# A change to a kernel

A Trainium2 kernel in raw Bass. Each change is traced through the code before it is run; then its result is given, and at the end why.

## The inputs

From the reference program:

~~~python
kernel_name = 'mk_decoder_postln_d1_seqx_r4_e0d5b6'
~~~

The reference program's inputs, by name, type and shape:

~~~text
x: float32 [2, 1024, 256]
ctx_1024: float32 [2, 77, 256]
mask_BxSxS2_ik1: int32 [2, 1024, 77]
L0_attn_Wq: float32 [256, 256]
L0_attn_Wk: float32 [256, 256]
L0_attn_Wv: float32 [256, 256]
L0_xattn_Wq: float32 [256, 256]
L0_xattn_bq: float32 [256]
L0_xattn_Wk: float32 [256, 256]
L0_xattn_bk: float32 [256]
L0_xattn_Wv: float32 [256, 256]
L0_xattn_bv: float32 [256]
L0_xattn_Wo: float32 [256, 256]
L0_xattn_bo: float32 [256]
L0_ffn_Wg: float32 [256, 8]
L0_ffn_bg: float32 [8]
L0_ffn_W1: float32 [8, 256, 512]
L0_ffn_b1: float32 [8, 512]
L0_ffn_W2: float32 [8, 512, 256]
L0_ffn_b2: float32 [8, 256]
L0_ffn_gamma: float32 [256]
L0_ffn_beta: float32 [256]
~~~

## The kernel

This version passes the check below. Parts that the changes do not touch are left out, as marked.

~~~python
from contextlib import ExitStack
import concourse.bass as bass
from concourse import mybir
ALU = mybir.AluOpType
ACT = mybir.ActivationFunctionType
AX_X = mybir.AxisListType.X
F32 = mybir.dt.float32
BF16 = mybir.dt.bfloat16
I32 = mybir.dt.int32
U32 = mybir.dt.uint32
P = 128
B, S, D = 2, 1024, 256
H, HD = 16, 16
SC = 77
NE, F = 8, 512
NT = B * S // P
C2 = D // P
TG = B * S // 512
# ... lines 19 to 21 left out
KT = S // P
UNITS = 2 * NGRP
STEPS = KT * GH
# ... lines 25 to 31 left out
FAR = 3
# ... lines 33 to 56 left out
HT = NT // 2
# ... lines 58 to 64 left out
FREE = 320
def build(nc, t):
    with ExitStack() as ctx:
# ... lines 68 to 71 left out
        bank = [ctx.enter_context(nc.psum_tensor(f"bank{i}", [P, 512], F32)) for i in range(4, 8)]
        quad = ctx.enter_context(nc.psum_tensor("quad", [P, 4, 512], F32))
        bank = [quad[:, i, :] for i in range(4)] + [b[:, :] for b in bank]
# ... lines 75 to 85 left out
        before = sb("before", [P, P])
# ... lines 87 to 111 left out
        spot = sb("spot", [P, HT, NE])
        ranked = sb("ranked", [P, HT + 1, NE])
        spots = sb("spots", [P, 2, HT, NE])
# ... lines 115 to 128 left out
        xbeta = [v[:, 0:HT * D].rearrange("p (n d) -> p n d", d=D) for v in xbeta]
# ... lines 130 to 143 left out
        v_all = sb1("v_all", [P, NGRP, KT, GH, VW])
# ... lines 145 to 190 left out
        yg = sb("yg", [P, HT, 2, D])
        loaded = {n: sem(n) for n in ("const_loaded", "soon_loaded", "late_loaded")}
        w_loaded = [sem(f"w_loaded{i}") for i in range(3)]
        xT_loaded = [sem(f"xT_loaded{i}") for i in range(TG)]
        qk_ready, hi_done, rest_done, mid_done, parts_done, low_done = map(sem, ("qk_ready", "hi_done", "rest_done", "mid_done", "parts_done", "low_done"))
        parts_stored = [sem(f"parts_stored{i}") for i in range(RING)]
        v_ready, v_done, v_zeroed = sem("v_ready"), sem("v_done"), sem("v_zeroed")
        ones_set = sem("ones_set")
        stack_loaded = [sem(f"stack_loaded{i}") for i in range(2)]
        max_ready, max_taken = sem("max_ready"), sem("max_taken")
        neg_hi, neg_parts, neg_turned, neg_rows = map(sem, ("neg_hi", "neg_parts", "neg_turned", "neg_rows"))
        neg_loaded = sem("neg_loaded")
        scores_ready, probs_ready, probs_used = map(sem, ("scores_ready", "probs_ready", "probs_used"))
        o_copied, o_turned, o_recip, o_normed = map(sem, ("o_copied", "o_turned", "o_recip", "o_normed"))
        out_stored = sem("out_stored")
        mask_step = sem("mask_step")
        cross_ready, k2_done, v2_done = sem("cross_ready"), sem("k2_done"), sem("v2_done")
        chain, root_wanted, root_done = map(sem, ("chain", "root_wanted", "root_done"))
        last_shifted, last_divided = sem("last_shifted"), sem("last_divided")
        x1_done, x1_turned, x1T_done, x1b_done = map(sem, ("x1_done", "x1_turned", "x1T_done", "x1b_done"))
        v2_placed, v2_zeroed = sem("v2_placed"), sem("v2_zeroed")
        q2_ready, q2_done = sem("q2_ready"), sem("q2_done")
        s2_ready, s2_taken, s2_max, s2_shifted, p2_exp = map(sem, ("s2_ready", "s2_taken", "s2_max", "s2_shifted", "p2_exp"))
        s2_summed, s2_recip, p2_done, p2_turned, pT_done = map(sem, ("s2_summed", "s2_recip", "p2_done", "p2_turned", "pT_done"))
        o2_ready, o2T_done = sem("o2_ready"), sem("o2T_done")
        y2_ready, y2_done = sem("y2_ready"), sem("y2_done")
        x2_done, x2_turned, x2T_done, xrow_done, xlow_done = map(sem, ("x2_done", "x2_turned", "x2T_done", "xrow_done", "xlow_done"))
        logits_ready, gap_done, gap_exp, stat_done, mom_done = map(sem, ("logits_ready", "gap_done", "gap_exp", "stat_done", "mom_done"))
        pool_chain, xb_done = sem("pool_chain"), sem("xb_done")
        last_done = sem("last_done")
        logits_taken, constants_set, constants_done = sem("logits_taken"), sem("constants_set"), sem("constants_done")
        w_fetched = [sem("w1_fetched"), sem("w2_fetched")]
        out_done = sem("out_done")
        w_split, w_loaded_all, b2_loaded = map(sem, ("w_split", "w_loaded_all", "b2_loaded"))
        w_stored = [sem("w1_stored"), sem("w2_stored")]
        zeros_set = sem("zeros_set")
        filled, scattered = [sem(f"filled{h}") for h in range(2)], [sem(f"scattered{h}") for h in range(2)]
        chosen_done, ranks_ready, ranks_taken, row_done, tab_done = map(sem, ("chosen_done", "ranks_ready", "ranks_taken", "row_done", "tab_done"))
        xb_loaded = [sem(f"xb_loaded{i}") for i in range(XB)]
        xb_turned, xbT_done = sem("xb_turned"), sem("xbT_done")
        h_ready, hid_done, hh_done, hl_done = map(sem, ("h_ready", "hid_done", "hh_done", "hl_done"))
        y_ready, y_done = sem("y_ready"), sem("y_done")
        ys_stored = [sem(f"ys_stored{i}") for i in range(YB)]
        yg_loaded = [sem(f"yg_loaded{i}") for i in range(HT // 2)]
        dest_done = sem("dest_done")
        mixed, normed = sem("mixed"), sem("normed")
        tile_loaded = [sem(f"tile_loaded{n}") for n in range(HT)]
        y_weighted, first_scaled, first_done = map(sem, ("y_weighted", "first_scaled", "first_done"))
        block = ctx.enter_context(nc.Block())
# ... lines 240 to 246 stand in the diff
        X2_BANK = (6, 6, 0)
        BLOCKS = 2 * HB
        MIX, FIRST, LAST = (HB + 6, HB + 12), (HB + 9, HB + 15), (HB + 12, HB + 18)
        FETCHED = HB + 9
        SPREAD1 = [5 + j // 2 if j < HT else 1 + j for j in range(2 * HT)]
        JOBS = [(g, w, half) for b in range(B) for half in range(2) for g in (2 * b, 2 * b + 1) for w in (0, 1)]
        QK_JOBS, V_JOBS, EARLY_JOBS = 4 * TG, 2 * TG, 8
        QK_BANK = [(4, 5, 0, 1)[n % 4] if n < EARLY_JOBS else 7 for n in range(QK_JOBS)]
        def job_of(u):
            n = EARLY_JOBS - 1 + u
            return n if EARLY_JOBS <= n < QK_JOBS else None
        V_BANK = [6 + m % 2 for m in range(V_JOBS)]
        def unit_slot(k):
            return (k // 2) % 2
        def await_outputs(eng, h):
            for i in range(YB):
                eng.wait_ge(ys_stored[i], 16 * len(range(i, (h + 1) * HB, YB)))
        def load_outputs(eng, h, i):
            src = ys[h][4 * P * i:4 * P * (i + 1), :].rearrange("(n p j) d -> p n (j d)", n=2, j=2)
            eng.dma_start(yg[:, 2 * i:2 * i + 2, :, :].rearrange("p n j d -> p n (j d)"), src).then_inc(yg_loaded[i], 16)
        def load_tile(eng, n):
            src = ys[1][2 * P * n:2 * P * (n + 1), :].rearrange("(p j) d -> p (j d)", j=2)
            eng.dma_start(yg[:, n, :, :].rearrange("p j d -> p (j d)"), src).then_inc(tile_loaded[n], 16)
        @block.sync
        def _(sp):
            sp.dma_start(w_in["wq"][:, :, :], t["wqT"].rearrange("(c p) n -> p c n", p=P)).then_inc(w_loaded[0], 16)
            def load_input(g):
                sp.dma_start(xT[:, :, g * 512:(g + 1) * 512],
                             t["xT"].rearrange("(c p) n -> p c n", p=P)[:, :, g * 512:(g + 1) * 512]).then_inc(xT_loaded[g], 16)
            for g in range(2):
                load_input(g)
                if g == 0:
                    for i, n in enumerate(("wk", "wv")):
                        sp.dma_start(w_in[n][:, :, :], t[n + "T"].rearrange("(c p) n -> p c n", p=P)).then_inc(w_loaded[i + 1], 16)
                    sp.dma_start(ident[:, :], t["ident"]).then_inc(loaded["const_loaded"], 16)
            def load_late():
                late = [(w_in[n][:, :, :], t[n].rearrange("(c p) n -> p c n", p=P)) for n in ("cwq", "cwo")]
                late += [(before[:, :], t["before"]), (b1[:, :, :], t["b1"].rearrange("e (c p) -> p e c", p=P)),
                         (maski, t["mask"].rearrange("(n p) s -> p n s", p=P)),
                         (xres[:, :, :], t["x"].rearrange("(n p) d -> p n d", p=P))]
                assert len(late) == LATE
                with nc.allow_non_contiguous_dma(reason="the small bias of the experts goes over the partitions"):
                    for dst, src in late:
                        sp.dma_start(dst, src).then_inc(loaded["late_loaded"], 16)
            def store_parts(n):
                g, w, half = JOBS[n]
                b, name = g // 2, "qk"[w]
                layout = {"q": "d (h j s) -> h j d s", "k": "d (j h s) -> h j d s"}[name]
                for part in range(3):
                    if part == 0:
                        sp.wait_ge(hi_done, n + 1)
                    elif part == 1:
                        sp.wait_ge(mid_done, n + 1)
                    elif n < 4:
# ... lines 301 to 336 left out
            def sp_unit(it, k, last):
# ... lines 338 to 340 left out
                if job_of(u) is not None:
# ... lines 342 to 356 left out
            def load_block(m):
                h, i = m // HB, m % HB
                if i == 0:
                    sp.wait_ge(scattered[h], 16 * 2 * HT)
# ... lines 361 to 378 left out
            for m in range(LEAD, BLOCKS):
                load_block(m)
                if m == FETCHED:
                    await_outputs(sp, 0)
                    for i in range(HT // 2):
# ... lines 384 to 388 left out
            for n in range(0, HT, 2):
# ... lines 390 to 393 left out
        def _(pe):
            def project(n, c):
                g, w, half = JOBS[n]
                if c == 0:
# ... lines 398 to 400 left out
                    elif 4 <= n < EARLY_JOBS:
# ... lines 402 to 406 left out
            def project_v(m, steps):
                g, pair = m // 2, m % 2
                if steps[0] == 0:
# ... lines 410 to 416 left out
                    elif m == 5:
# ... lines 418 to 450 left out
            def turn_negmax(u, k, first=False):
# ... lines 452 to 455 left out
                if u and job_of(u - 1) is not None:
# ... lines 457 to 466 left out
            def values(u, k, i):
                kt, j = i // 4, i % 4
                pe.wait_ge(probs_ready, u * STEPS + i + 3)
                pe.matmul(bank[6][32 * j:32 * j + VW, :], v_all[:, u // 2, kt, j, :], probs[:, i % PR, :],
                          start=(kt == 0), stop=(kt == KT - 1), skip_group_check=True).then_inc(probs_used, 1)
# ... lines 472 to 477 left out
                project_v(m, range(4))
            pe.wait_ge(rest_done, EARLY_JOBS)
            pe.wait_ge(ones_set, 3)
            pe.wait_ge(stack_loaded[0], 16 * LOADS)
            values_left = [(m, step) for m in range(4, V_JOBS) for step in range(4)]
            for p in range(16):
                max_pair(0, 0, p)
                if p in (1, 2):
                    project_k2(p - 1)
                elif p in (3, 4):
                    project_v2(p - 3)
                for m, step in values_left[:2 if 6 <= p < 12 else 1 if p >= 12 else 0]:
                    project_v(m, (step,))
                    values_left.remove((m, step))
            assert not values_left
            max_pair(1, 1, 0)
            turn_negmax(0, 0, first=True)
            for p in range(1, AHEAD0):
                max_pair(1, 1, p)
            pe.wait_ge(neg_loaded, 32)
            for i in range(3):
                scores(0, 0, i)
            def turn_x1(g):
                pe.wait_ge(x1_done, g * 4 + 4)
                if g == 0:
                    pe.wait_ge(loaded["late_loaded"], 16 * LATE)
                    pe.wait_ge(max_taken, UNITS * 16 + 2)
                elif g == 1:
                    pe.wait_ge(o_normed, UNITS + 1)
                elif g > 1:
                    pe.wait_ge(y2_done, g * 4 - 4)
                for c in range(C2):
                    for i in range(4):
                        tr = pe.transpose(bank[X1_BANK[g] + c][:, i * P:i * P + P], x1[:, i, c * P:c * P + P], ident[:, :])
                    tr.then_inc(x1_turned, 1)
            def project_q2(g, half):
                if half == 0:
                    pe.wait_ge(x1T_done, g * 2 + 2)
                for c in range(C2):
                    mm = pe.matmul(bank[Q2_BANK[g] + half], w_in["cwq"][:, c, half * P:half * P + P], x1T[:, c, :], start=(c == 0), stop=(c == C2 - 1))
                mm.then_inc(q2_ready, 1)
            def scores2(n, half):
                g, i = n // 4, n % 4
                if i == 0:
                    pe.wait_ge(q2_done, g * 2 + half + 1)
                if half == 0:
                    if n:
# ... lines 525 to 532 stand in the diff
                    mm = pe.matmul(bank[e][:, 0:4 * SC], q2T[:, half, i * P:i * P + P],
                                   kbd[:, g // 2, half, 4 * (e % 2):4 * (e % 2) + 4, :].rearrange("p h s -> p (h s)"),
                                   start=True, stop=True)
                if half == 1:
                    mm.then_inc(s2_ready, 1)
            def turn_probs(n, between):
                if n < NT - 2:
                    pe.wait_ge(p2_done, n + 1)
                else:
                    pe.wait_ge(last_divided, n - NT + 3)
                for j, chunks in enumerate(TURNS):
                    m = 3 * n + j
                    if m >= 2:
                        pe.wait_ge(pT_done, m - 1)
                    for k, (half, c) in enumerate(chunks):
                        flat = sc2[:, n % SR, half * HALF:(half + 1) * HALF, :].rearrange("p h s -> p (h s)")
                        tr = pe.transpose(bank[4 + m % 2][0:VROWS[c], k * P:k * P + P], flat[:, c * P:c * P + VROWS[c]], ident[:, :])
                    tr.then_inc(p2_turned, 1)
                    if j:
                        between(j - 1)
            def values2(g, half, queries=slice(0, 4 * P)):
                if half == 0:
                    pe.wait_ge(pT_done, 12 * g + 3 * (queries.stop // P))
                    pe.wait_ge(q2_done, min(2 * g + 4, 2 * TG))
                    if g:
                        pe.wait_ge(y2_done, 4 * g)
                        pe.wait_ge(x2T_done, min(2 * g, 2 * TG - 4))
                for c in range(VC):
                    mm = pe.matmul(bank[6 + half][:, queries], vbd[0:VROWS[c], g // 2, half, c, :], pT[0:VROWS[c], half, c, queries],
                                   start=(c == 0), stop=(c == VC - 1))
                if queries.stop == 4 * P:
                    mm.then_inc(o2_ready, 1)
            def project_o2(g):
                pe.wait_ge(o2T_done, g * 2 + 2)
                for i in range(4):
                    for c in range(C2):
                        mm = pe.matmul(bank[6 + i // 2][:, (i % 2) * D:(i % 2 + 1) * D], o2T[:, c, i * P:i * P + P], w_in["cwo"][:, c, :],
                                       start=(c == 0), stop=(c == C2 - 1))
                    mm.then_inc(y2_ready, 1)
            def turn_x2(g):
                pe.wait_ge(x2_done, g * 4 + 4)
                pe.wait_ge(q2_done, min(2 * g + 6, 2 * TG))
                if g == TG - 2:
                    pe.wait_ge(s2_taken, NT)
                for c in range(C2):
                    for i in range(4):
                        tr = pe.transpose(bank[X2_BANK[g] + c][:, i * P:i * P + P], xres[:, 4 * g + i, c * P:c * P + P], ident[:, :])
# ... lines 580 to 590 left out
            def logits2(g):
# ... lines 592 to 594 left out
                elif g:
                    pe.wait_ge(logits_taken, g)
                for i in range(4):
                    for c in range(C2):
                        mm = pe.matmul(LOGITS[g][:, i * NE:(i + 1) * NE], x2T[:, c, i * P:(i + 1) * P], wg[:, c, :],
                                       start=(c == 0), stop=(c == C2 - 1))
                mm.then_inc(logits_ready, 1)
            def rank(g):
                h = g // 2
                pe.wait_ge(chosen_done, g + 1)
                if h:
                    pe.wait_ge(logits_taken, TG)
                if g == 0:
                    pe.wait_ge(constants_done, 2)
                for i in range(4):
                    n = 4 * (g % 2) + i
                    pe.matmul(RANKS[h][:, n, :], before16[:, :], chosen[:, 4 * g + i, :], start=(n == 0), stop=True, skip_group_check=True)
                    later = chosen[:, 4 * g + i:4 * g + i + 1, :].to_broadcast([P, HT - n, NE])
                    mm = pe.matmul(RANKS[h][:, n + 1:HT + 1, :], ones16[:, :], later, start=(n == 0), stop=True, skip_group_check=True)
                mm.then_inc(ranks_ready, 1)
            pairs = [(1, p) for p in range(AHEAD, 16)] + [(2, p) for p in range(AHEAD - 1)]
            when = [pairs[2 * m:2 * m + 2] for m in range(KT)]
# ... lines 617 to 627 left out
            def unit(it, k, last):
                u = it * 4 + k
                def ahead(i):
                    if i < STEPS:
                        scores(u, k, i)
                    elif not (last and k == 3):
# ... lines 634 to 648 left out
                for m in range(KT):
# ... lines 650 to 663 left out
                    if m in (2, 3) and job_of(u) is not None:
# ... lines 665 to 667 left out
                    if last and k == 3:
                        if m == 0:
                            turn_x1(0)
                        elif m == 1:
# ... lines 672 to 674 left out
                        elif m in START2:
                            for half in range(2):
                                scores2(START2.index(m), half)
                heads(KT - 1)
# ... lines 679 to 688 left out
            for n in range(NT):
                g, i = n // 4, n % 4
                def next_scores(half):
                    if n + FAR < NT:
                        scores2(n + FAR, half)
# ... lines 694 to 697 left out
                elif i == 3 and g < TG - 1:
# ... lines 699 to 715 left out
                elif n in (NT - 3, NT - 1):
# ... lines 717 to 729 left out
            def hidden(m):
# ... lines 731 to 739 left out
                else:
                    pe.wait_ge(logits_taken, max(m + 1, 2))
# ... lines 742 to 765 left out
            for m in range(BLOCKS):
# ... lines 767 to 773 left out
                elif m == 2:
                    logits2(TG - 1)
                elif m == 4:
# ... lines 777 to 779 left out
        def _(dve):
# ... lines 781 to 832 left out
                return links[0]
            def link(ins):
                dve.wait_ge(chain, mark(ins))
            roots = [0]
            MEAN, VAR, RSTD, T0, T1, ROOT = range(6)
            def start_moments(lo, hi):
                row = [lnv[:, i, lo:hi] for i in range(8)]
                me, ve, mo, vo = (stats[:, lo:hi, i] for i in (1, 2, 4, 5))
                dve.tensor_tensor(row[T1], ve, vo, ALU.add).then_inc(chain, 1)
                dve.tensor_tensor(row[MEAN], me, mo, ALU.add).then_inc(chain, 1)
                links[0] += 2
                link(dve.tensor_tensor(row[T0], me, mo, ALU.subtract))
                dve.tensor_scalar(row[MEAN], row[MEAN], 0.5, None, ALU.mult).then_inc(chain, 1)
                dve.tensor_tensor(row[T0], row[T0], row[T0], ALU.mult).then_inc(chain, 1)
                links[0] += 2
                link(dve.tensor_scalar(row[T1], row[T1], 1.0 / D, EPS, ALU.mult, ALU.add))
                dve.scalar_tensor_tensor(row[VAR], row[T0], 0.25, row[T1], ALU.mult, ALU.add).then_inc(root_wanted, 1)
            def root_moments(lo, hi):
                row = [lnv[:, i, lo:hi] for i in range(8)]
                roots[0] += 1
                dve.wait_ge(root_done, roots[0])
                link(dve.tensor_tensor(row[T0], row[ROOT], row[ROOT], ALU.mult))
                link(dve.scalar_tensor_tensor(row[T0], row[T0], -0.5, row[VAR], ALU.mult, ALU.mult))
                link(dve.scalar_tensor_tensor(row[RSTD], row[T0], 1.5, row[ROOT], ALU.add, ALU.mult))
            def moments(lo, hi):
                start_moments(lo, hi)
                root_moments(lo, hi)
            def add_attention(tiles):
                marks = {}
                for n in list(tiles) + [None]:
                    if n is not None:
                        b, h, q = n // 8, n // 4 % 2, n % 4
                        xv = xres[:, n, :].rearrange("p (g f c) -> p g f c", g=2, f=2)
                        marks[n] = mark(dve.tensor_tensor(xv, xv, attn_v[:, b, h, q], ALU.add))
                    for m in [m for m in marks if n is None or m < n]:
                        dve.wait_ge(chain, marks.pop(m))
                        bn = dve.bn_stats(stats[:, m, :], xres[:, m, :])
                return bn
            attn_v = attn[:, :, :, :, :].rearrange("p (b g) (f h) q c -> p b h q g f c", b=B, h=2)
            def norm_tile(out, n, src=xres):
                return dve.tensor_scalar(out, src[:, bass.ds(n, 1), :].rearrange("p o d -> p (o d)"),
                                         lnv[:, MEAN, bass.ds(n, 1)], lnv[:, RSTD, bass.ds(n, 1)], ALU.subtract, ALU.mult)
            def norm_x1(g):
                if g:
                    dve.wait_ge(x1_turned, g * 2)
                    dve.wait_ge(x1b_done, 4 * g)
                for i in range(4):
# ... lines 880 to 886 stand in the diff
                dve.tensor_tensor(sc2[:, n % SR, :, :].rearrange("p (e h) s -> p e h s", e=4),
# ... lines 888 to 893 stand in the diff
                dve.wait_ge(p2_exp, n + 1)
                dve.tensor_reduce(sum2[:, n % SR, :], sc2[:, n % SR, :, :], AX_X, ALU.add).then_inc(s2_summed, 1)
                dve.wait_ge(s2_summed, n + 1)
                dve.reciprocal(inv2[:, n % SR, :], sum2[:, n % SR, :]).then_inc(s2_recip, 1)
            def over_heads(v):
                return v.rearrange("p (h o) -> p h o", o=1).to_broadcast([P, H, SC])
            def last_shift():
                n = NT - 1
                dve.wait_ge(s2_max, n + 1)
                sc = sc2[:, n % SR, :, :]
                dve.tensor_tensor(sc, sc, over_heads(max2[:, n % SR, :]), ALU.subtract).then_inc(last_shifted, 1)
            def last_divide(n):
                dve.wait_ge(s2_recip, n + 1)
                sc = sc2[:, n % SR, :, :]
                dve.tensor_tensor(sc, sc, over_heads(inv2[:, n % SR, :]), ALU.mult).then_inc(last_divided, 1)
            def residual2(g):
                dve.wait_ge(x1b_done, 4 * g + 4)
                for i in range(5):
                    n = 4 * g + i
                    if i < 4:
                        dve.wait_ge(y2_ready, (n | 1) + 1)
                        dve.tensor_tensor(xres[:, n, :], bank[6 + i // 2][:, (i % 2) * D:(i % 2 + 1) * D], xres[:, n, :], ALU.add).then_inc(y2_done, 1)
                    if i:
                        dve.wait_ge(y2_done, n)
                        bn = dve.bn_stats(stats[:, n - 1, :], xres[:, n - 1, :])
                return bn
            def norm_x2(g):
                for n in range(4 * g, 4 * g + 4):
                    dve.tensor_scalar(xres[:, n, :], xres[:, n, :], lnv[:, MEAN, n:n + 1], lnv[:, RSTD, n:n + 1],
                                      ALU.subtract, ALU.mult).then_inc(x2_done, 1)
            def top_two(g):
                tiles = slice(4 * g, 4 * g + 4)
                dve.wait_ge(logits_ready, g + 1)
                dve.tensor_tensor(logits[:, tiles, :], LOGITS[g].rearrange("p (n e) -> p n e", e=NE),
                                  bg[:, :].rearrange("p (o e) -> p o e", o=1).to_broadcast([P, 4, NE]), ALU.add).then_inc(logits_taken, 1)
                dve.wait_ge(logits_taken, g + 1)
                for n in range(4 * g, 4 * g + 4):
                    mx = dve.max(top[:, n, :], logits[:, n, :])
                link(mx)
                for n in range(4 * g, 4 * g + 4):
                    mx = dve.max_index(topi[:, n, :], top[:, n, :], logits[:, n, :])
                link(mx)
                link(dve.tensor_copy(topf[:, tiles, :], topi[:, tiles, :]))
                for j in range(2):
                    pk = dve.tensor_tensor(pick[:, j, tiles, :], iota[:, 0:NE].rearrange("p (o e) -> p o e", o=1).to_broadcast([P, 4, NE]),
                                           topf[:, tiles, j:j + 1].to_broadcast([P, 4, NE]), ALU.is_equal)
                link(pk)
                dve.tensor_tensor(chosen[:, tiles, :], pick[:, 0, tiles, :], pick[:, 1, tiles, :], ALU.add).then_inc(chosen_done, 1)
                dve.tensor_copy(tag[:, tiles, 0], slots[:, tiles])
                dve.tensor_copy(tag[:, tiles, 1], topf[:, tiles, 0])
            def place(h):
                tiles = slice(HT * h, HT * h + HT)
                count, ends, starts = (blocks[:, i, :] for i in range(3))
                total = ranked[:, HT, :]
# ... lines 948 to 956 left out
                link(dve.scalar_tensor_tensor(spot[:, :, :], starts.rearrange("p (o e) -> p o e", o=1).to_broadcast([P, HT, NE]), float(P),
                                              ranked[:, 0:HT, :], ALU.mult, ALU.add))
# ... lines 959 to 968 left out
            def weigh(h):
                tiles = slice(HT * h, HT * h + HT)
# ... lines 971 to 1000 left out
            def mix(g):
                h = g // 2
                for n in range(4 * g, 4 * g + 4):
                    if h:
                        dve.wait_ge(tile_loaded[n % HT], 16)
                    else:
                        dve.wait_ge(yg_loaded[n // 2], 16)
                    ins = dve.scalar_tensor_tensor(acc[:, n, :], yg[:, n % HT, 0, :], gw[:, n, 2:3], xres[:, n, :], ALU.mult, ALU.add)
                link(ins)
                for n in range(4 * g, 4 * g + 4):
                    ins = dve.scalar_tensor_tensor(acc[:, n, :], yg[:, n % HT, 1, :], gw[:, n, 3:4], acc[:, n, :], ALU.mult, ALU.add)
# ... lines 1012 to 1020 left out
            def unit(it, k, last):
                u = it * 4 + k
                job = job_of(u)
                if last and k == 3:
                    normalise(u - 1)
                else:
                    for p in range(AHEAD if u else AHEAD0, 16):
                        reduce_max(u + 1, k + 1, p)
                        if p == AHEAD + 2 and u:
                            normalise(u - 1)
                    negate(u + 1, k + 1)
                    if job is not None:
                        split_rest(job)
                if last and k == 2:
                    keep_negrows(u + 1, k + 1)
                elif not (last and k == 3):
                    for p in range(AHEAD):
                        reduce_max(u + 2, k + 2, p)
                        if p == 1:
                            keep_negrows(u + 1, k + 1)
                        elif p == 2 and job is not None:
                            split_mid(job)
                        elif p == 3 and job is not None:
                            split_low(job)
                if last and k == 3:
                    dve.wait_ge(o_normed, UNITS)
                    add_attention(range(KT, KT + 4))
                    dve.wait_ge(mask_step, MASK_STEPS)
                    take(0)
                    take(1)
                    sum_probs(0)
                    take(2)
                    norm_x1(1)
                    sum_probs(1)
                if last and k == 2:
                    dve.wait_ge(loaded["late_loaded"], 16 * LATE)
                    dve.wait_ge(v_done, V_JOBS)
                    dve.wait_ge(o_normed, 2 * KT // 2 + 1)
                    link(add_attention(range(KT)))
                    moments(0, KT)
                    norm_x1(0)
            for it in range(3):
                for k in range(4):
                    unit(it, k, False)
            for k in range(4):
                unit(3, k, True)
            normalise(UNITS - 1)
            for n in range(NT):
                g, i = n // 4, n % 4
                if n == 0:
# ... lines 1071 to 1108 stand in the diff
            norm_x2(TG - 2)
            top_two(TG - 2)
            bn = residual2(TG - 1)
            link(bn)
            start_moments(NT - 4, NT)
            def group_stats(k, g):
                dve.wait_ge(mixed if k == 0 else normed, g + 1)
                for n in range(4 * g, 4 * g + 4):
                    dve.bn_stats(stats[:, n, :], acc[:, n, :]).then_inc(stat_done, 1)
                dve.wait_ge(stat_done, 4 * ORDER.index((k, g)) + 4)
                start_moments(4 * g, 4 * g + 4)
            def first_norm(g):
                root_moments(4 * g, 4 * g + 4)
                dve.wait_ge(xb_done, g + 1)
                tiles = range(4 * g, 4 * g + 4)
                for n in tiles:
                    ins = dve.scalar_tensor_tensor(acc[:, n, :], acc[:, n, :], lnv[:, MEAN, n:n + 1], rows["gamma"][:, :], ALU.subtract, ALU.mult)
                link(ins)
                for n in tiles:
                    ins = dve.scalar_tensor_tensor(acc[:, n, :], acc[:, n, :], lnv[:, RSTD, n:n + 1], xbeta[n // HT][:, n % HT, :], ALU.mult, ALU.add)
                ins.then_inc(normed, 1)
            def last_moments(g):
                lo, hi = 4 * g, 4 * g + 4
                root_moments(lo, hi)
                dve.scalar_tensor_tensor(lnv[:, 6, lo:hi], lnv[:, MEAN, lo:hi], -1.0, lnv[:, RSTD, lo:hi], ALU.mult, ALU.mult).then_inc(mom_done, 1)
            def last_norm(g):
                root_moments(4 * g, 4 * g + 4)
                for n in range(4 * g, 4 * g + 4):
                    dve.tensor_scalar(acc[:, n, :], acc[:, n, :], lnv[:, MEAN, n:n + 1], lnv[:, RSTD, n:n + 1],
                                      ALU.subtract, ALU.mult).then_inc(last_done, 1)
            for m in range(BLOCKS):
                send_rows(m)
                split_hidden(m)
                if m:
                    keep_y(m - 1)
                if m == 0:
                    root_moments(NT - 4, NT)
                    norm_x2(TG - 1)
                    weigh(0)
                elif m == 1:
                    low_x2(TG - 2)
                elif m == 2:
                    low_x2(TG - 1)
                elif m == 3:
                    top_two(TG - 1)
                elif m == 5:
                    place(1)
                elif m == 7:
# ... lines 1157 to 1173 left out
            def scale_first(g):
                lo, hi = 4 * g, 4 * g + 4
                root_moments(lo, hi)
# ... lines 1177 to 1201 left out
        def _(act):
# ... lines 1203 to 1207 left out
            def keep_values(m):
                act.wait_ge(v_ready, m + 1)
                g, pair = m // 2, m % 2
                for i in range(2):
                    tile = 4 * g + 2 * pair + i
                    b, kt = tile // KT, tile % KT
# ... lines 1214 to 1304 left out
            def unit(it, k, last):
                u = it * 4 + k
                for i in range(2, STEPS):
                    exps(u, k, i)
                    if i == 18 and job_of(u) is not None:
                        high(job_of(u))
                    if last and k == 3:
                        if i == 5:
                            keep_x1T(0)
                        elif i == 9:
                            keep_q2(0)
                        elif i == 4 * START2[1] + 5:
                            exp2(0)
                        elif i == 4 * START2[2] + 5:
# ... lines 1319 to 1332 left out
            for n in range(NT):
# ... lines 1334 to 1339 left out
                if n + FAR - 1 < NT:
                    exp2(n + FAR - 1)
# ... lines 1342 to 1360 left out
            def exp_gap(h):
                act.wait_ge(gap_done, h + 1)
                act.activation(gw[:, HT * h:HT * h + HT, 1], gw[:, HT * h:HT * h + HT, 0], ACT.Exp).then_inc(gap_exp, 1)
# ... lines 1364 to 1374 left out
            for m in range(BLOCKS):
# ... lines 1376 to 1380 left out
                elif m == 6:
# ... lines 1382 to 1387 left out
            for n in range(1, HT, 2):
                load_tile(act, n)
            for n in range(NT - 4, NT):
                act.wait_ge(tile_loaded[n % HT], 16)
                for j in range(2):
                    act.activation(yg[:, n % HT, j, :], yg[:, n % HT, j, :], ACT.Copy, scale=gw[:, n, 2 + j:3 + j]).then_inc(y_weighted, 1)
# ... lines 1394 to 1402 left out
        def _(pool):
# ... lines 1404 to 1467 left out
                pool.wait_ge(w_split, 2 * m + 2)
                pool.dma_start(dst[:, e, :], two[:, :, :].rearrange("p h n -> p (h n)")).then_inc(w_stored[k], 16)
            pool.wait_ge(v_done, V_JOBS)
            pool.wait_ge(qk_ready, QK_JOBS)
            pool.wait_ge(zeros_set, 1)
            for k in range(2):
                fetch_weights(0, k)
            for e in range(NE):
                fill_sorted(e // FILLS, e % FILLS)
                for k in range(2):
                    split_weights(e, k)
                    if e + 1 < NE:
                        fetch_weights(e + 1, k)
            for h in range(2):
                pool.wait_ge(filled[h], 16 * FILLS)
            def root(k, lo, hi):
                pool.wait_ge(root_wanted, k)
                pool.tensor_tensor(lnv[:, 5, lo:hi], lnv[:, 1, lo:hi], power[:, lo:hi], ALU.pow).then_inc(root_done, 1)
            def add_bias2(n):
                pool.wait_ge(x1_done, n // 4 * 4 + 4)
                pool.tensor_tensor(xres[:, n, :], x1[:, n % 4, :], rows["cbo"][:, :], ALU.add).then_inc(x1b_done, 1)
            def scatter(n, j):
                h = n // HT
                pool.wait_ge(row_done, h + 1)
                pool.wait_ge(xlow_done, n + 1)
                pool.indirect_dma_start(xs[h], bass.IndirectOffsetOnAxis(ap=rowof[:, j, n:n + 1], axis=0), xsend[:, n, :], None).then_inc(scattered[h], 16)
            def over_heads(v):
                return v.rearrange("p (h o) -> p h o", o=1).to_broadcast([P, H, SC])
            def shift(n):
                pool.wait_ge(s2_max, n + 1)
                sc = sc2[:, n % SR, :, :]
                pool.tensor_tensor(sc, sc, over_heads(max2[:, n % SR, :]), ALU.subtract).then_inc(s2_shifted, 1)
            def divide(n):
                pool.wait_ge(s2_recip, n + 1)
                sc = sc2[:, n % SR, :, :]
                pool.tensor_tensor(sc, sc, over_heads(inv2[:, n % SR, :]), ALU.mult).then_inc(p2_done, 1)
            root(1, 0, KT)
            for n in range(4):
                add_bias2(n)
            shift(0)
            shift(1)
            divide(0)
            shift(2)
            divide(1)
            for n in range(NT - 3):
                g, i = n // 4, n % 4
# ... lines 1514 to 1528 stand in the diff
                    shift(n + FAR)
                if i in (1, 2) and g < TG - 1:
                    add_bias2(4 * g + 2 + 2 * i)
# ... lines 1532 to 1538 stand in the diff
                h = m // HB
                pool.wait_ge(y_done, m + 1)
                pool.indirect_dma_start(ys[h], bass.IndirectOffsetOnAxis(ap=dest[:, m % XB:m % XB + 1], axis=0), ysb[:, m % YB, :], None, bounds_check=2 * S - 1, oob_is_err=False).then_inc(ys_stored[m % YB], 16)
            def add_beta(g):
                pool.wait_ge(x2_done, 4 * g + 4)
                pool.wait_ge(s2_ready, NT)
                pool.wait_ge(o2_ready, 2 * TG)
                own = slice(4 * (g % 2), 4 * (g % 2) + 4)
                pool.tensor_tensor(xbeta[g // 2][:, own, :], xres[:, 4 * g:4 * g + 4, :],
                                   rows["beta"][:, :].rearrange("p (o d) -> p o d", o=1).to_broadcast([P, 4, D]), ALU.add).then_inc(xb_done, 1)
            root(6, NT - 4, NT)
            for m in range(BLOCKS):
                send_block(m)
                for j, at in enumerate(SPREAD1):
                    if at == m:
                        pool.wait_ge(h_ready, m + 4)
                        scatter(HT + j // 2, j % 2)
                if m in (HB - 3, HB - 1, HB + 1, HB + 3):
                    add_beta((m - (HB - 3)) // 2)
                for g in range(2):
                    for k, at in enumerate((MIX, FIRST)):
                        if m == at[g] + 1:
                            root(7 + ORDER.index((k, g)), 4 * g, 4 * g + 4)
            for k, g in ORDER[4:]:
                root(7 + ORDER.index((k, g)), 4 * g, 4 * g + 4)
def kernel(**inputs):
    import numpy as np
    import concourse.bacc as bacc
    from concourse.bass_utils import run_bass_kernel_spmd as run
    x = np.ascontiguousarray(inputs["x"]).reshape(B * S, D)
    def a(name):
        return np.ascontiguousarray(inputs[name])
    arrays = {
        "ctxT": np.ascontiguousarray(a("ctx_1024").reshape(B * SC, D).T), "mask": a("mask_BxSxS2_ik1").reshape(B * S, SC),
        "cwq": a("L0_xattn_Wq"), "cwk": a("L0_xattn_Wk"), "cwv": a("L0_xattn_Wv"), "cwo": a("L0_xattn_Wo"),
        "cbq": a("L0_xattn_bq"), "cbk": a("L0_xattn_bk"), "cbv": a("L0_xattn_bv"), "cbo": a("L0_xattn_bo"),
        "wg": a("L0_ffn_Wg"), "bg": a("L0_ffn_bg"), "w1": a("L0_ffn_W1"), "b1": a("L0_ffn_b1"),
        "w2": a("L0_ffn_W2"), "b2": a("L0_ffn_b2"), "gamma": a("L0_ffn_gamma"), "beta": a("L0_ffn_beta"),
        "x": x, "xT": np.ascontiguousarray(x.T),
        "wqT": np.ascontiguousarray(np.asarray(inputs["L0_attn_Wq"]).T),
        "wkT": np.ascontiguousarray(np.asarray(inputs["L0_attn_Wk"]).T),
        "wvT": np.ascontiguousarray(np.asarray(inputs["L0_attn_Wv"]).T),
        "ident": np.eye(P, dtype=np.float32),
        "block8": np.repeat(np.eye(8, dtype=np.float32), HD, axis=0),
        "iota": np.tile(np.arange(HB, dtype=np.float32), (P, 1)),
        "slots": np.arange(NT * P, dtype=np.float32).reshape(NT, P).T % S * 2,
        "before": np.triu(np.ones((P, P), np.float32), 1),
# ... lines 1586 to 1592 left out
~~~

## The check

Each version is built for the chip and then run in the instruction-level simulator with its race detector on. The run must end, and the outputs must be finite and agree with the reference within bounds. A version can fail by a data race, a semaphore race, a deadlock, NaN or inf, wrong values, a read of memory that it has not written, or a refusal by the build. The simulator fills memory that was never written with NaN and refuses most reads of bytes that still belong to an earlier tile.

## Change 1, to the kernel above

~~~diff
--- before.py
+++ after.py
@@ -240,7 +240,7 @@
         ORDER = [(0, 0), (1, 0), (0, 1), (1, 1), (0, 2), (0, 3), (1, 2), (1, 3)]
         X1_BANK, Q2_BANK = [0, 6, 6, 6], [2, 6, 6, 6]
         START2 = (2, 3, 5)
-        LOGITS = [bank[i][:, c:c + 4 * NE] for i, c in ((0, FREE), (0, FREE), (2, 0), (3, 0))]
+        LOGITS = [bank[i][:, c:c + 4 * NE] for i, c in ((2, FREE), (2, FREE), (2, 0), (3, 0))]
         RANKS = [bank[3][:, c:c + (HT + 1) * NE].rearrange("p (n e) -> p n e", e=NE) for c in (FREE, 128)]
         Y_BANK = (6, 7)
         SCORED = (9, 13)
@@ -525,8 +525,8 @@
                         pe.wait_ge(s2_taken, n)
                     if n in SCORED:
                         logits2(SCORED.index(n))
-                    elif n - 1 in SCORED:
-                        pe.wait_ge(logits_taken, SCORED.index(n - 1) + 1)
+                elif n in SCORED:
+                    pe.wait_ge(logits_taken, SCORED.index(n) + 1)
                 if n == NT - 2 and half == 1:
                     pe.wait_ge(ranks_taken, 1)
                 for e in (2 * half, 2 * half + 1):
@@ -880,7 +880,7 @@
                     n = g * 4 + i
                     dve.tensor_scalar(x1[:, i, :], xres[:, n, :], lnv[:, MEAN, n:n + 1], lnv[:, RSTD, n:n + 1],
                                       ALU.subtract, ALU.mult).then_inc(x1_done, 1)
-            def take(n):
+            def take(n, between=None):
                 dve.wait_ge(s2_ready, n + 1)
                 if n >= SR:
                     dve.wait_ge(p2_turned, 3 * (n - SR) + 3)
@@ -888,6 +888,8 @@
                                   quad[:, :, 0:4 * SC].rearrange("p e (h s) -> p e h s", s=SC),
                                   cap[:, n:n + 1, :].rearrange("p o (u s) -> p o u s", u=1).to_broadcast([P, 4, 4, SC]),
                                   ALU.min).then_inc(s2_taken, 1)
+                if between is not None:
+                    between()
                 dve.wait_ge(s2_taken, n + 1)
                 dve.tensor_reduce(max2[:, n % SR, :], sc2[:, n % SR, :, :], AX_X, ALU.max).then_inc(s2_max, 1)
             def sum_probs(n):
@@ -1071,38 +1073,41 @@
                     dve.wait_ge(o_normed, UNITS + 1)
                     add_attention((KT + 4, KT + 5))
                 if i == 1:
+                    if 0 < g < TG - 1:
+                        norm_x2(g - 1)
                     sum_probs(n + 1)
-                    if 0 < g < TG - 1:
-                        root_moments(4 * g - 4, 4 * g)
-                        norm_x2(g - 1)
                     if g == TG - 1:
                         last_divide(n + 1)
                     sum_probs(n + 2)
                     if g == TG - 1:
                         last_divide(n + 2)
-                elif i in (0, 3) and 1 < n + 1 < NT:
+                elif i == 3 and g < TG - 1 or i == 0 and 0 < g < TG - 1:
                     sum_probs(n + 1)
+                    if n == NT - 5:
+                        sum_probs(n + 2)
                 if i == 0 and g:
                     bn = residual2(g - 1)
                     link(bn)
                     start_moments(4 * g - 4, 4 * g)
+                if n == 3:
+                    root_moments(KT, NT)
+                    norm_x1(2)
                 if i == 3 and g == 1:
                     norm_x1(3)
                 if n == NT - 5:
                     place(0)
-                if n + FAR < NT:
+                if n + FAR in SCORED:
+                    top_two(SCORED.index(n + FAR))
+                if i == 0 and 0 < g < TG - 1:
+                    take(n + FAR, lambda: root_moments(4 * g - 4, 4 * g))
+                elif n + FAR < NT:
                     take(n + FAR)
                 if n + FAR == NT - 1:
                     last_shift()
-                if n + FAR in SCORED:
-                    top_two(SCORED.index(n + FAR))
                 if n == 2:
                     bn = add_attention((KT + 6, KT + 7))
                     link(bn)
                     start_moments(KT, NT)
-                elif n == 3:
-                    root_moments(KT, NT)
-                    norm_x1(2)
                 if i == 2 and 0 < g < TG - 1:
                     low_x2(g - 1)
             root_moments(NT - 8, NT - 4)
@@ -1514,15 +1519,15 @@
                 if i == 1:
                     divide(n + 1)
                     divide(n + 2)
-                elif i in (0, 3) and n:
+                elif i == 3 or i == 0 and 0 < g < TG - 1:
                     divide(n + 1)
                 if n == NT - 5:
-                    for k in range(2):
-                        for j in range(2):
-                            scatter(k, j)
+                    divide(n + 2)
+                    for j in range(2):
+                        scatter(0, j)
                 elif n == NT - 4:
                     for j in range(2):
-                        scatter(2, j)
+                        scatter(1, j)
                 if i == 0 and g:
                     root(2 + g, 4 * g - 4, 4 * g)
                 if n + FAR < NT - 1:
@@ -1532,7 +1537,7 @@
                     add_bias2(4 * g + 3 + 2 * i)
                 if n == 2:
                     root(2, KT, NT)
-            for k in range(3, HT):
+            for k in range(2, HT):
                 for j in range(2):
                     scatter(k, j)
             def send_block(m):
~~~

### Trace

1. Hunks in order.
 - LOGITS[0], LOGITS[1]: bank 0 to bank 2, columns 320..351.
 - scores2: the `logits_taken` wait moves from `scores2(n+1, 0)` to `scores2(n, 1)`, for n = 9 and 13.
 - take: optional `between` callback after the read of `quad`.
 - DVE loop: norm_x2, root_moments, sum_probs and norm_x1(2) move; top_two now stands before take(n + FAR).
 - Pool loop: divide(13) moves to n = 11; scatters become tile 0 at n = 11, tile 1 at n = 12, and tiles 2..7 after the loop.

2. Logits in bank 2: can score matmuls meet the DVE read? `scores2(9, 0)` waits for `s2_taken` 9, so take(8) has finished reading bank 2. logits2(0) then writes bank 2, columns 320..351. Half 0 writes banks 0 and 1 only. Half 1 now waits `logits_taken` 1 before writing banks 2 and 3. The score's `start=True` clears has_written bits over bank 2 (the Trainium skill, PSUM page), but the logits are complete and already read by then. n = 13 repeats this with index 1. The inner access closes on the `elif n in SCORED` wait.

3. Does that new wait deadlock? take(9) needs `s2_ready` 10, which follows `scores2(9, 1)`, which needs `logits_taken` 1. DVE at n = 6 now runs top_two(0) before take(9), and top_two needs only `logits_ready` 1 from half 0. No cycle; n = 10 with 13 is the same.

4. sum_probs coverage. Before the loop: 0, 1. n=1: 2, 3. n=3: 4. n=4: 5. n=5: 6, 7. n=7: 8. n=8: 9. n=9: 10, 11. n=11: 12, 13. n=13: 14, 15. Each appears once and in order, so the counts `n + 1` hold. sum_probs(13) at n=11 needs exp2(13), which ACT issues in its n=11 trip; its shift(13) comes from Pool at n=10 after take(13). Pool divides: 0, 1 first, then 2, 3; 4; 5; 6, 7; 8; 9; 10, 11; 12, 13. That makes 14 increments of `p2_done`, and tiles 14 and 15 go through `last_divided`.

5. Moments. At n=4 DVE runs residual2(0), start_moments(0, 4), then take(7) with root_moments inside. Pool at n=4 runs divide(5), root(3), then shift(7). root(3) comes before shift(7), so the `root_done` 3 wait is met without needing max of tile 7. norm_x2(0) at n=5 follows RSTD, which `link` has closed. n=8 repeats with root 4; root 5 is at n=12, read after the loop. At n=3 root_moments(KT, NT) takes root 2, issued by Pool at the end of its n=2 trip. norm_x1(2) needs `x1_turned` 4 and `x1b_done` 8. add_bias2(6) and (7) are in Pool's trips n=1 and 2, and the turn of group 1 must precede scores2(4), whose take(4) is already past. Closed.

6. Scatters. At n=11 Pool does divide(13) before waiting for `row_done` 1, and place(0) on DVE at n=11 follows sum_probs(13). shift(14) follows place(0) and take(14). Tiles 0..7 are each sent twice: 0 at n=11, 1 at n=12, 2..7 afterwards. The total is unchanged.

7. What did the old order of take and top_two protect? Another user of bank 3 is `RANKS[0]`: columns 320..391, 9 × 8 columns. rank(0) and rank(1) write it after `pe.wait_ge(chosen_done, g + 1)`. For h = 0 the only further wait printed is `constants_done`. take(13) reads all four banks of `quad`, bank 3 included, columns 0..307. Formerly `chosen_done` 2 was raised by top_two(1), issued after take(13) and after its own `s2_taken` 14 wait; rank(1) therefore implied that the read of bank 3 had finished. Now `chosen_done` 2 precedes take(13).

8. Can PE's place for rank restore the order? The call of rank is in left-out lines, but its place is bounded by printed ones. `scores2(14, 1)` waits `ranks_taken` 1, so place(0)'s input, rank(1), must be issued before it. On the other side, in the original kernel `chosen_done` 2 came after take(13), which needs scores2(13, 1), so rank(1) is issued after scores2(13, 1), inside turn_probs(10). What remains is the tail of trip 10, or trip 11 up to `scores2(14, 1)`.

9. In that window the only printed wait for `s2_taken` 14 is in `scores2(14, 0)`. turn_probs itself calls no rank, and the printed body of next_scores calls only scores2. A rank call in the main trip after turn_probs(10), or before turn_probs(11), has no `s2_taken` 14 behind it. A call after scores2(14, 1) would have hung the passing kernel. A rank call after scores2(14, 0) would be ordered; the four lines 694 to 697 must also hold the turn_probs call and an `if` with its body for the printed `elif`, which leaves little room for it there.

10. Run it: PE finishes scores2(13, 1) and raises `s2_ready` 14. DVE is in top_two(1), raises `chosen_done` 2, issues two small tag copies, then take(13), a read of 4 × 308 columns. PE sees `chosen_done` 2 and starts eight matmuls into bank 3. The columns are disjoint, but the PSUM page of the Trainium skill says that a TensorE write and a VectorE read in one bank and quadrant collide whatever the columns, without arbitration. Nothing orders the pair: `s2_ready` covers the scores, not the ranks. rank(0), needing only `chosen_done` 1, lies in the same window, since a score matmul with `start=True` between it and rank(1) would clear its bits; it is equally unordered with take(13).

11. Weighing. The logits move, sums, roots and scatters close. The displaced order between take(13) and rank(1) in bank 3 does not close on any printed wait, and the windows lie almost on top of each other. The call site is unprinted, which keeps some doubt. The forecast is a PSUM bank conflict between the rank matmuls and DVE's read of the scores.

Verdict before the run: it fails with a data race (chance of passing: 27 in 100).

### Result

The version passed the check. It also gave the right result on a Trainium2 chip.

## Why change 1 passed

A near version failed with a data race:

~~~text
PsumBankConflict: PSUM bank conflict (core 0): DVE READ(quad) and the earlier PE WRITE(quad) both use PSUM bank 4, partitions 0-31, and nothing orders them: the earlier instruction is PE instruction #1863 and engine DVE is only synchronized with PE instructions through #1862.
Prior Instruction I-3868 :  PE Matmult out=[dt.float32@quad_set:[[2048, 128], [1, 308]]] in=[dt.float32@kbd_set+1232:[[2464, 128], [1, 308]], dt.float32@q2T_set+128:[[1024, 128], [1, 128]]] start_tensor_calc=True stop_tensor_calc=True tile_size=(128, 128) tile_position=(0, 0) 
[cut]
~~~

From that version to this one:

~~~diff
--- before.py
+++ after.py
@@ -241,5 +241,5 @@
         X1_BANK, Q2_BANK = [0, 6, 6, 6], [2, 6, 6, 6]
         START2 = (2, 3, 5)
-        LOGITS = [bank[i][:, c:c + 4 * NE] for i, c in ((0, FREE), (0, FREE), (2, 0), (3, 0))]
+        LOGITS = [bank[i][:, c:c + 4 * NE] for i, c in ((2, FREE), (2, FREE), (2, 0), (3, 0))]
         RANKS = [bank[3][:, c:c + (HT + 1) * NE].rearrange("p (n e) -> p n e", e=NE) for c in (FREE, 128)]
         Y_BANK = (6, 7)
@@ -526,6 +526,6 @@
                     if n in SCORED:
                         logits2(SCORED.index(n))
-                    elif n - 1 in SCORED:
-                        pe.wait_ge(logits_taken, SCORED.index(n - 1) + 1)
+                elif n in SCORED:
+                    pe.wait_ge(logits_taken, SCORED.index(n) + 1)
                 if n == NT - 2 and half == 1:
                     pe.wait_ge(ranks_taken, 1)
@@ -1082,5 +1082,5 @@
                     if g == TG - 1:
                         last_divide(n + 2)
-                elif i == 3 or i == 0 and 0 < g < TG - 1:
+                elif i == 3 and g < TG - 1 or i == 0 and 0 < g < TG - 1:
                     sum_probs(n + 1)
                     if n == NT - 5:
~~~

The easiest place to break was the gate logits' PSUM bank. `logits2(0)` is issued inside `scores2(9, 0)`, and `top_two(0)` reads `LOGITS[0]` on DVE before `take(9)`.

In the near version the logits sit in bank 0, which half 0 of the scores also writes, right after the logits. The only wait on `logits_taken` in `scores2` stood at `n - 1 in SCORED`, one tile later. With `top_two` moved ahead of `take`, DVE reads `quad` bank 0 (PSUM bank 4 in the message's numbering) after synchronizing only through PE #1862, while score matmul #1863, `kbd_set+1232` with 308 columns into `quad_set` offset 0, is unordered with the read. The offsets give `g // 2` = 1, half 0, `e` = 0 and `i` = 1, so tile 9 or 13. `take` of that tile waits for `s2_ready` behind both halves, so the unordered read is that of `top_two`, against the first half-0 score matmul.

This version puts the logits in bank 2, which half 0 (banks 0 and 1) does not touch, and `pe.wait_ge(logits_taken, SCORED.index(n) + 1)` holds half 1 until DVE has read them. No cycle: `top_two` needs only `logits_ready`, raised before that wait. The third differing line is not part of this fault: it keeps `sum_probs(16)`, for a tile that does not exist, from being called at n = 15.

The rule, that a PE write and a DVE read of one bank and quadrant need an order whatever the columns, is stated by the PSUM page of the Trainium skill; the message reports the conflict by bank and partitions.

The trace in hindsight. Steps 2 and 3 had the deciding place and closed it correctly. Step 7 is right about what the old order protected, and this sentence of step 9 holds on the printed lines: "A rank call in the main trip after turn_probs(10), or before turn_probs(11), has no `s2_taken` 14 behind it." Step 10 went wrong: it assumed such a position for `rank(1)`, though no printed line places the call there, and the pass refutes its "Nothing orders the pair" and the forecast of step 11.

Step 9 itself named a position, after `scores2(14, 0)`, whose printed `pe.wait_ge(s2_taken, n)` orders take(13) before the ranks, then discounted it by estimating how much the omitted lines could hold. The printed `if n == NT - 2 and half == 1` wait on `ranks_taken` sits between the halves of tile 14, so ranks after half 0 fit the structure. The pass agrees with such an order; it does not print the call.

Step 8's bounds, after `scores2(13, 1)` and before `scores2(14, 1)`, follow from the printed waits, and its window includes that position. Step 10's "equally unordered" for rank(0) falls with the same assumption. Step 5 has a slip that changes nothing: add_bias2(6) and (7) are both in Pool's trip n=2, while trip n=1 has (4) and (5).

To carry over. When a DVE read of PSUM is moved ahead of another, check which PE writes share its bank before the next wait on that read, and do not forecast a race from a call whose position is not printed.
